# A change to a kernel

A Trainium2 kernel in raw Bass. Each change is traced through the code before it is run; then its result is given, and at the end why.

## The inputs

From the reference program:

~~~python
kernel_name = 'mk_adj_resnorm_d4_adj_r2_85d72c'
~~~

The reference program's inputs, by name, type and shape:

~~~text
x: float32 [8, 1024, 128]
adj: float32 [1024, 1024]
L0_gnn_g_w: float32 [257]
L0_gnn_g_b: float32 []
L0_gnn_weight: float32 [128, 128]
L0_gnn_bias: float32 [128]
L1_gnn_w: float32 [128, 128]
L1_gnn_a_src: float32 [128]
L1_gnn_a_dst: float32 [128]
L2_gnn_Theta1: float32 [640, 128]
L2_gnn_bias: float32 [128]
L3_gnn_weight_1: float32 [128, 128, 7]
~~~

## The kernel

This version passes the check below. Parts that the changes do not touch are left out, as marked.

~~~python
from contextlib import ExitStack
import concourse.bass as bass
from concourse import mybir
ALU = mybir.AluOpType
ACT = mybir.ActivationFunctionType
F32 = mybir.dt.float32
F32R = mybir.dt.float32r
BF16 = mybir.dt.bfloat16
U8 = mybir.dt.uint8
P = 128
S = 2
Q4 = 4
# ... lines 13 to 30 left out
):
    B, N, D = x.shape
    NB = N // P
    PAIRS = B // S
# ... lines 35 to 37 left out
    K_CONV = w_conv.shape[2]
# ... lines 39 to 53 left out
    with ctx:
        def sb(name, shape, dt=F32):
            return ctx.enter_context(nc.sbuf_tensor(name, shape, dt))
        def sem(name):
            return ctx.enter_context(nc.semaphore(name))
        def twice(name, cols):
            with ExitStack() as c:
                plain = c.enter_context(nc.sbuf_tensor(f"{name}_plain", [P, cols], F32))
            return plain, sb(name, [P, cols], F32R)
# ... lines 63 to 73 left out
        ident = sb("ident", [P, P])
# ... lines 75 to 77 left out
        w0 = sb("w0", [P, D + 2])
        w1 = sb("w1", [P, D + 2])
# ... lines 80 to 96 stand in the diff
        att_w_t = shift_t[:, 0, :]
        unwanted_plain, unwanted_r = twice("unwanted", N // 2)
        unwanted = unwanted_plain[:].bitcast(BF16)
        e_sd = sb("e_sd", [P, B, NB, 2])
        e_d2 = sb("e_d2", [P, B, NB])
        e_d8 = sb("e_d8", [P, B, NB])
# ... lines 103 to 122 left out
        RING = 5
        ring = ctx.enter_context(nc.psum_tensor("ring", [P, RING, 512], F32))
# ... lines 125 to 130 stand in the diff
            return (r3, r4)[n // 4][:, (n % 4) * N:(n % 4 + 1) * N]
        theta_all = r3[:, 0:K_CHEB * D].rearrange("p (k o) -> p k o", o=D)
        conv_all = r3[:, N:N + K_CONV * D]
# ... lines 134 to 139 left out
        def x_t0(p):
            return (r5[:], r4[:, 0:2 * N], r5[:], r3[:, 2 * N:4 * N])[p].rearrange("p (s n) -> p s n", s=S)
# ... lines 142 to 178 left out
        place, kinds = {}, []
        def unit(kind, *name):
            place[name] = len(kinds)
            kinds.append(kind)
# ... lines 183 to 189 left out
        def unit_at(ib):
            for half in range(2):
                unit("d", "at", ib, half)
        def unit_turn(p, s):
            for half in range(2):
                unit("a", "turn", p, s, half)
        def unit_head(p, s):
            for g in range(3):
                unit("a", "head", p, s, g)
# ... lines 199 to 224 stand in the diff
                unit("d", "row", p, ib)
                if ib == 5:
                    if p == PAIRS - 1:
                        unit("a", "shift", 1)
# ... lines 229 to 265 left out
        for p in range(PAIRS):
# ... lines 267 to 276 left out
            for ib in range(4, NB):
                unit("d", "z", p, ib)
        for q in range(QUADS):
            for ib in range(NB):
                if last_row(q, ib):
                    unit("d", "f", q, ib, 0)
                    unit("d", "f", q, ib, 1)
# ... lines 284 to 289 stand in the diff
        w0_in = sem("w0_in")
        adj_in = [sem(f"adj_in{n}") for n in range(NB)]
        w_r_in = sem("w_r_in")
        mix_in = sem("mix_in")
        att_in = sem("att_in")
        theta_in = sem("theta_in")
        conv_in = sem("conv_in")
        bias_in = sem("bias_in")
        zeroed = sem("zeroed")
        made = sem("made")
# ... lines 300 to 307 left out
        unit_ready = sem("unit_ready")
        freed = {"a": sem("freed_by_scalar"), "d": sem("freed_by_vector")}
# ... lines 310 to 318 stand in the diff
        h_saved = [sem(f"h_saved{b}") for b in range(B)]
        h_in = [sem(f"h_in{s}") for s in range(S)]
        dst_out = [sem(f"dst_out{b}") for b in range(B)]
        dst_in = [sem(f"dst_in{s}") for s in range(S)]
        shift_ready = sem("shift_ready")
        shift_out = [sem(f"shift_out{b}") for b in range(B)]
        shift_in = [sem(f"shift_in{s}") for s in range(S)]
        tile_free = sem("tile_free")
# ... lines 327 to 363 left out
        def _(sp):
# ... lines 365 to 384 left out
            def spread_shift(b):
                sp.wait_ge(shift_out[b], 16)
                sp.dma_start(shift_both(b % S), shift_row[b].partition_broadcast(P)).then_inc(shift_in[b % S], 16)
            def next_batch(b):
                sp.wait_ge(leaky_done, NB * (b - S + 1))
                spread_shift(b)
                sp.wait_ge(tile_free, NB * (b - S + 1))
                sp.wait_ge(h_saved[b], 16)
                sp.dma_start(h_ext[:, b % S, :, 0:D], h_kept[b]).then_inc(h_in[b % S], 16)
            for s in range(S):
                for half in range(2):
                    sl = slice(half * NB // 2, (half + 1) * NB // 2)
                    sp.dma_start(pair_of(0)[:, sl, s, :], x_v[s][:, sl, :]).then_inc(x0_in[s][half], 16)
# ... lines 398 to 410 stand in the diff
            spread_dst(1)
            keep_h(2)
# ... lines 413 to 436 left out
            shift_to_row(4)
            next_batch(3)
# ... lines 439 to 444 stand in the diff
                if n == 2:
                    sp.wait_ge(plain_in[0], 16)
                    sp.wait_ge(plain_lo_in[0], 16)
                sp.wait_ge(plain_saved[n % 2], 32 * (n // 2 + 1))
                sp.dma_start(at_lo[:, :, n * P:(n + 1) * P].bitcast(F32), plain_cols[1, n]).then_inc(plain_lo_in[n], 16)
# ... lines 450 to 455 stand in the diff
                sp.dma_start(at_lo[:, :, ib * P:(ib + 1) * P].bitcast(F32), at_cols[1, ib]).then_inc(at_in[ib], 16)
            for k in range(2):
                sp.wait_ge(sq_saved[k], 32 * NB)
            for ib in range(NB):
                sp.wait_ge(unit_ready, place["ut", PAIRS - 1, ib // 4, S - 1] + 1)
                sp.dma_start(at_hi[:, :, ib * P:(ib + 1) * P].bitcast(F32), sq_cols[0, ib]).then_inc(at_in[ib], 16)
                sp.dma_start(at_lo[:, :, ib * P:(ib + 1) * P].bitcast(F32), sq_cols[1, ib]).then_inc(at_in[ib], 16)
            def store(q, b0, b1, part=(0, Q4), n=0):
                sp.wait_ge(normed, q * NB + b1 + n)
                for s in range(*part):
                    sp.dma_start(out_v[Q4 * q + s][:, b0:b1, :], xq[q][:, b0:b1, s, :]).then_inc(stored, 16)
# ... lines 467 to 473 left out
        def _(pe):
            begun = [0]
            def bank(*name):
                u = place[name]
                if u >= RING:
                    pe.wait_ge(freed[kinds[u - RING]], order[u - RING])
                return u % RING
            def ready(ins, *name):
                assert begun[0] == place[name], (name, begun[0])
                begun[0] += 1
                ins.then_inc(unit_ready, 1)
# ... lines 485 to 498 left out
            def transposes_adj(ib):
                pe.wait_ge(adj_in[ib], 16)
                for half in range(2):
                    b = bank("at", ib, half)
                    for k in range(4):
                        jb = half * 4 + k
                        last = nc.tensor.transpose(ring[:, b, k * P:(k + 1) * P],
                                                   staged(ib)[:, jb * P:(jb + 1) * P], ident[:])
                    ready(last, "at", ib, half)
            def values(p, batches=range(S)):
                for s in batches:
                    pe.wait_ge(freed["a"], order[place["x", p, s, 1]])
                    for g, (b0, n) in enumerate(GROUPS):
                        b = bank("v", p, s, g)
                        for k in range(n):
# ... lines 514 to 540 stand in the diff
                    pe.wait_ge(freed["d"], order[place["at", ib, 1]])
                b = bank("row", p, ib)
                for jb in range(NB):
                    if ib == 0 and jb % 3 == 0:
                        pe.wait_ge(freed["d"], order[place["v", p, S - 1, jb // 3]])
                    for n, (a, v) in enumerate(((at_hi, v_hi), (at_hi, v_lo), (at_lo, v_hi))):
# ... lines 547 to 560 stand in the diff
                    b = bank("turn", p, s, half)
                    for k in range(4):
                        last = nc.tensor.transpose(ring[:, b, k * P:(k + 1) * P],
                                                   pair_of(p)[:, half * 4 + k, s, :], ident[:])
                    ready(last, "turn", p, s, half)
            def heads(p, s):
                pe.wait_ge(freed["a"], order[place["turn", p, s, 1]])
# ... lines 568 to 573 left out
            def turn_dst(b):
                pe.wait_ge(freed["a"], order[place["head", b // S, b % S, 2]])
# ... lines 576 to 662 left out
            def conv_products_x(p, ib):
# ... lines 664 to 666 left out
                for s in range(S):
                    for n, (lo, w) in enumerate(((0, 0), (1, 0), (0, 1))):
                        nc.tensor.matmul(ring[:, b, s * 2 * D:(s + 1) * 2 * D], x_tt(ib // 2, lo)[:, ib % 2, s, :],
                                         w3_parts[w][:, 0:2 * D], start=(s == 0 and n == 0), stop=False,
                                         skip_group_check=True)
            def conv_products_u(p, ib):
# ... lines 673 to 675 left out
                for s in range(S):
                    for n, (lo, w) in enumerate(((0, 0), (1, 0), (0, 1))):
                        last = nc.tensor.matmul(ring[:, b, s * 2 * D:(s + 1) * 2 * D],
                                                u_tt(s, lo)[:, (ib % 4) * P:(ib % 4 + 1) * P],
                                                w3_parts[w][:, 2 * D:4 * D], start=False, stop=(n == 2),
                                                skip_group_check=True)
# ... lines 682 to 702 left out
            pe.wait_ge(made, 1)
            for s in range(S):
# ... lines 705 to 707 left out
                warm(3)
# ... lines 709 to 764 stand in the diff
                    transposes_x(p + 1, 1)
# ... lines 766 to 785 left out
            for p in range(PAIRS):
                more = p + 1 < PAIRS
# ... lines 788 to 832 left out
        def _(act):
# ... lines 834 to 839 stand in the diff
                    nc.scalar.activation(x_t0(p)[:, s, half * HALF:(half + 1) * HALF], ring[:, u % RING, :], ACT.Copy,
                                         accum_out=x_sum[:, s, half:half + 1]).then_inc(freed["a"], 1)
            def value_high(p, batches=range(S)):
                for s in batches:
                    for g, (b0, n) in enumerate(GROUPS):
                        u = place["v", p, s, g]
                        act.wait_ge(unit_ready, u + 1)
                        nc.scalar.activation(v_hi[:, b0:b0 + n, s, :], v_view(u % RING, n)[:, :, 0:D], ACT.Copy,
                                             scale=w_r[:, 0:1]).then_inc(v_hi_done, 1)
            def copy_small(to, n, *name):
# ... lines 850 to 858 stand in the diff
                    act.wait_ge(unit_ready, u + 1)
                    nc.scalar.activation(at_hi[:, 4 * half:4 * half + 4, ib * P:(ib + 1) * P],
                                         ring[:, u % RING, :].rearrange("p (k c) -> p k c", k=4),
                                         ACT.Copy).then_inc(hi_done, 1)
            def norm0(p, half):
                act.wait_ge(nm0_ready, 2 * p + half + 1)
                for ib in range(4 * half, 4 * half + 4):
                    for s in range(S):
                        blk = pair_of(p)[:, ib, s, :]
                        last = nc.scalar.activation(blk, blk, ACT.Identity, bias=nm0[:, ib, s:s + 1],
                                                    scale=rs0[:, ib, s:s + 1])
# ... lines 870 to 878 left out
            def copy_heads(p, s):
# ... lines 880 to 882 left out
                for g, (b0, n) in enumerate(GROUPS):
                    u = place["head", p, s, g]
                    act.wait_ge(unit_ready, u + 1)
                    src = v_view(u % RING, n)
                    to = h_ext[:, s, b0:b0 + n, 0:D] if p == 0 else h_stage[:, b0:b0 + n, :]
# ... lines 888 to 906 left out
            def norm1(b):
                p, s = b // S, b % S
                act.wait_ge(nm1_ready, b + 1)
                for ib in range(NB):
                    blk = pair_of(p)[:, ib, s, :]
                    last = nc.scalar.activation(blk, blk, ACT.Identity, bias=nm1[:, s, ib:ib + 1],
                                                scale=rs1[:, s, ib:ib + 1])
# ... lines 914 to 934 left out
            def norm2(p, half):
                act.wait_ge(nm2_ready, 2 * p + half + 1)
                for ib in range(4 * half, 4 * half + 4):
                    for s in range(S):
                        blk = pair_of(p)[:, ib, s, :]
                        last = nc.scalar.activation(blk, blk, ACT.Identity, bias=nm2[:, ib, s:s + 1],
                                                    scale=rs2[:, ib, s:s + 1])
# ... lines 942 to 952 left out
            def t3_high(p, t):
                u = place["t3", p, t]
                act.wait_ge(unit_ready, u + 1)
                nc.scalar.activation(x_tt(t, 0).rearrange("p k s d -> p (k s d)"), ring[:, u % RING, :],
                                     ACT.Copy).then_inc(t3_hi_done, 1)
            def w3_high():
                act.wait_ge(w3_ready, 1)
                nc.scalar.activation(w3_parts[0], w3[:].rearrange("p k d -> p (k d)"), ACT.Copy).then_inc(w3_hi_done, 1)
            def conv_high(p, ib):
                u = place["z", p, ib]
                act.wait_ge(unit_ready, u + 1)
                nc.scalar.activation(zq(p // 2, 0)[:, ib, 2 * (p % 2):2 * (p % 2) + 2, :],
                                     ring[:, u % RING, :].rearrange("p (s c) -> p s c", s=S)[:, :, 0:D],
                                     ACT.Copy).then_inc(zq_hi_done, 1)
            col = g_w.rearrange("(n a) -> n a", a=1)
            act.dma_start(w0[:, D:D + 1], col[D:2 * D, :]).then_inc(w0_in, 16)
# ... lines 969 to 974 stand in the diff
                    act.wait_ge(w_r_in, 16)
                value_high(0, (s,))
# ... lines 977 to 983 stand in the diff
                    act.wait_ge(freed["a"], order[u])
                    act.sem_inc(wt_done, 1)
                if ib == 4:
                    copy_small(w1[:, D:D + 2], 2, "wsd")
                    act.wait_ge(freed["a"], order[place["wsd",]])
# ... lines 989 to 991 left out
            for p in range(1, PAIRS):
                value_high(p)
                if p == 1:
                    norm0(0, 0)
# ... lines 996 to 1002 stand in the diff
                copy_turn(p - 1, 0)
# ... lines 1004 to 1043 left out
            for p in range(PAIRS):
                more = p + 1 < PAIRS
# ... lines 1046 to 1052 stand in the diff
                    expo(base + 2)
                for ib in range(NB):
                    high(p, 0, ib)
                if more:
                    for t in HOP_TILES[0]:
                        expo(base + t)
                for ib in range(NB):
                    high(p, 1, ib)
                    if p == 0 and ib == 1:
# ... lines 1062 to 1067 stand in the diff
                if more:
                    norm1(S * p + S)
# ... lines 1070 to 1092 left out
            act.dma_start(out_v[B - 1][:, NB - 1:NB, :], xq[QUADS - 1][:, NB - 1:NB, Q4 - 1, :]).then_inc(stored, 16)
        @block.vector
        def _(dve):
            count = [0]
            def link(ins):
                count[0] += 1
                ins.then_inc(step, 1)
                dve.wait_ge(step, count[0])
            def value_low(p):
                for s in range(S):
                    for g, (b0, n) in enumerate(GROUPS):
                        u = place["v", p, s, g]
                        src = v_view(u % RING, n)
                        dve.wait_ge(v_hi_done, p * 2 * 3 + s * 3 + g + 1)
# ... lines 1107 to 1113 stand in the diff
            def at_low(ib):
                for half in range(2):
                    dve.wait_ge(hi_done, 2 * ib + half + 1)
                    sl = (slice(None), slice(4 * half, 4 * half + 4), slice(ib * P, (ib + 1) * P))
                    nc.vector.tensor_tensor(at_lo[sl], ring[:, place["at", ib, half] % RING, :].rearrange("p (k c) -> p k c", k=4),
                                            at_hi[sl].bitcast(F32), ALU.subtract).then_inc(freed["d"], 1)
# ... lines 1120 to 1147 stand in the diff
                if p > 0 and ib % 4 == 0:
                    dve.wait_ge(nm0_ready, 2 * (p - 1) + ib // 4 + 1)
# ... lines 1150 to 1155 stand in the diff
                    nc.vector.tensor_scalar(e_d2[:, b, :], e_sd[:, b, :, 1], SLOPE, None, ALU.mult)
                    nc.vector.tensor_scalar(e_d8[:, b, :], e_sd[:, b, :, 1], 1.0 - SLOPE, None, ALU.mult)
                for ib in range(b0, b1):
                    count[0] += 1
                    nc.vector.tensor_tensor_reduce(unwanted, mask_n[:, ib, :], dst_bc(b % S), 1.0, 3 * FAR,
                                                   ALU.add, ALU.max, top[:, ib:ib + 1]).then_inc(step, 1)
                    dve.wait_ge(step, count[0])
                if b1 < NB:
                    return
                src = e_sd[:, b, :, 0]
                link(nc.vector.tensor_tensor(z_t[:], src, top[:], ALU.add))
                link(nc.vector.scalar_tensor_tensor(out=m_t[:], in0=z_t[:], scalar=SLOPE, in1=z_t[:],
                                                    op0=ALU.mult, op1=ALU.max))
                nc.vector.tensor_tensor(shift[:, b, 0, :], src, m_t[:], ALU.subtract)
                nc.vector.scalar_tensor_tensor(out=shift[:, b, 1, :], in0=src, scalar=SLOPE, in1=m_t[:],
                                               op0=ALU.mult, op1=ALU.subtract).then_inc(shift_ready, 1)
# ... lines 1172 to 1182 left out
            def attended(b):
                p, s = b // S, b % S
                dve.wait_ge(tile_free, NB * (b + 1))
                for k0, (b0, n) in enumerate(GROUPS):
                    src = att[:, k0, 0:n * (D + 1)].rearrange("p (k c) -> p k c", c=D + 1)
# ... lines 1188 to 1207 left out
            def block_low(jb):
                dve.wait_ge(block_hi_done, jb + 1)
                nc.vector.tensor_tensor(block_lo(jb), block_in(jb), block_hi(jb).bitcast(F32),
                                        ALU.subtract).then_inc(block_lo_done, 1)
            def square_low(u):
                dve.wait_ge(sq_hi_done, u + 1)
                nc.vector.tensor_tensor(square_out(u, 1), ring[:, place["sq", u] % RING, :],
                                        square_out(u, 0).bitcast(F32), ALU.subtract).then_inc(freed["d"], 1)
            def low(p, k, ib):
# ... lines 1217 to 1220 left out
                nc.vector.tensor_tensor(z(k, 1)[:, ib, :], ring[:, u % RING, 0:S * D], z(k, 0)[:, ib, :].bitcast(F32),
                                        ALU.subtract).then_inc(freed["d"], 1)
            def chebyshev(p, ib):
                u = place["h", p, 1, ib]
# ... lines 1225 to 1231 stand in the diff
                for s in range(S):
                    last = nc.vector.bn_stats(stats[:, ib % 2, s, :], pair_of(p)[:, ib, s, :])
                link(last)
# ... lines 1235 to 1239 left out
            def x_low(p):
                dve.wait_ge(x_hi_done, p + 1)
                nc.vector.tensor_tensor(x_split(1), pair_of(p), x_split(0).bitcast(F32), ALU.subtract).then_inc(x_lo_done, 1)
            def u_low(p, half, s):
                dve.wait_ge(u_hi_done, 2 * S * p + S * half + s + 1)
                nc.vector.tensor_tensor(u_tt(s, 1), ring[:, place["ut", p, half, s] % RING, :], u_tt(s, 0).bitcast(F32),
                                        ALU.subtract).then_inc(freed["d"], 1)
# ... lines 1247 to 1251 left out
            def w3_low():
                for b in range(B - S, B):
                    dve.wait_ge(dst_out[b], 16)
                    dve.wait_ge(shift_out[b], 16)
                dve.wait_ge(w3_hi_done, 1)
                nc.vector.tensor_tensor(w3_parts[1], w3[:].rearrange("p k d -> p (k d)"), w3_parts[0].bitcast(F32),
                                        ALU.subtract).then_inc(w3_lo_done, 1)
            def conv_low(p, ib):
                u = place["z", p, ib]
                sl = (slice(None), ib, slice(2 * (p % 2), 2 * (p % 2) + 2), slice(None))
                src = ring[:, u % RING, :].rearrange("p (s c) -> p s c", s=S)
# ... lines 1263 to 1287 left out
            def cheb_weights():
# ... lines 1289 to 1293 left out
                nc.vector.tensor_scalar(w2[:, 0, :], w2[:, 0, :], 2.0, None, ALU.mult).then_inc(w2_ready, 1)
            def conv_weights():
                dve.wait_ge(conv_in, 16)
                cv = conv_all.rearrange("p (o k) -> p k o", k=K_CONV)
                nc.vector.tensor_copy(w3[:, 1, :], cv[:, 0, :])
                for k, to in ((1, 3), (2, 0), (3, 2)):
                    last = nc.vector.tensor_tensor(w3[:, to, :], cv[:, k, :], cv[:, k + 3, :], ALU.add)
# ... lines 1301 to 1333 stand in the diff
                else:
                    maximum(S + 1, 0, 2)
                    block_low(0)
                relation(p, 6)
# ... lines 1338 to 1370 left out
            dve.wait_ge(bias_in, 16)
            for p in range(PAIRS):
                more = p + 1 < PAIRS
# ... lines 1374 to 1376 left out
                if more:
                    for t in HOP_TILES[0]:
# ... lines 1379 to 1385 stand in the diff
                    if more:
                        for t in HOP_TILES.get(ib + 1, ()):
                            scores(base + t)
# ... lines 1389 to 1394 stand in the diff
                        attended_stats(S * p + S + 1)
                    chebyshev(p, ib)
# ... lines 1397 to 1428 left out
        def _(pool):
            count = [0]
            tt = pool.tensor_tensor
            def link(ins):
                count[0] += 1
                ins.then_inc(pool_step, 1)
                pool.wait_ge(pool_step, count[0])
# ... lines 1436 to 1492 left out
            def save_square(u):
                jb, half = u // 2, u % 2
                pool.wait_ge(freed["d"], order[place["sq", u]])
                for k in range(2):
                    pool.dma_start(sq_kept[k, jb, :, half * HALF:(half + 1) * HALF],
                                   square_out(u, k).bitcast(F32)).then_inc(sq_saved[u % 2], 16)
            def weigh(p):
# ... lines 1500 to 1508 stand in the diff
            pool.affine_select(out=ident[:], in_=ident[:], compare_op=ALU.not_equal, fill=1.0,
# ... lines 1510 to 1521 stand in the diff
            for p in range(PAIRS):
# ... lines 1523 to 1531 left out
                if p == PAIRS - 2:
                    pool.wait_ge(unit_ready, place["row", p, NB - 1] + 1)
                    load_block(0)
            pool.wait_ge(unit_ready, place["row", PAIRS - 1, NB - 1] + 1)
# ... lines 1536 to 1585 left out
~~~

## The check

Each version is built for the chip and then run in the instruction-level simulator with its race detector on. The run must end, and the outputs must be finite and agree with the reference within bounds. A version can fail by a data race, a semaphore race, a deadlock, NaN or inf, wrong values, a read of memory that it has not written, or a refusal by the build. The simulator fills memory that was never written with NaN and refuses most reads of bytes that still belong to an earlier tile.

## Change 1, to the kernel above

~~~diff
--- before.py
+++ after.py
@@ -80,17 +80,17 @@
         a_sd = sb("a_sd", [P, 2])
         w_r = sb("w_r", [P, 1])
         gb = sb("gb", [P, 1])
-        g_i = sb("g_i", [P, 1])
         bias0 = sb("bias0", [P, D])
-        bias2 = sb("bias2", [P, D])
         w2 = sb("w2", [P, 3, D])
-        w3 = sb("w3", [P, 4, D])
-        s_j = sb("s_j", [P, NB, S, 1])
+        w3_plain, w3_r = twice("w3", 4 * D)
+        w3 = w3_plain[:].rearrange("p (k d) -> p k d", k=4)
+        s_ij = sb("s_ij", [P, NB, S, 2])
         x_sum = sb("x_sum", [P, S, 2])
-        u_sb = sb("u_sb", [P, S])
-        mix = sb("mix", [P, S, D])
-        row = sb("row", [P, S, D])
-        y_t = row
+        row_plain, row_r = twice("row", S * D)
+        y_t = row_plain[:].rearrange("p (s d) -> p s d", s=S)
+        lhs = sb("lhs", [P, S, 3, 32])
+        fac_r = sb("fac_n", [P, NB * 32], F32R)
+        flags = sb("flags", [P, 2])
         turned, turned_r = twice("turned", 4 * P)
         dst_t = turned[:, 0:S * P].rearrange("p (s c) -> p s c", s=S)
         shift_t = turned[:, S * P:2 * S * P].rearrange("p (s c) -> p s c", s=S)
@@ -125,6 +125,15 @@
         att = ctx.enter_context(nc.psum_tensor("att", [P, 3, 512], F32))
         GROUPS = [(0, 3), (3, 3), (6, 2)]
         TILES = 4
+        RANKS, PLACES = 9, 3 * 32
+        fac_plain = fac_r[:].bitcast(F32)
+        fac_n = fac_plain.rearrange("p (n c) -> p n c", n=NB)
+        fac_nr = fac_r[:].rearrange("p (n c) -> p n c", n=NB)
+        fac_t = w3_r[0:PLACES, 0:3 * P].rearrange("p (g c) -> p g c", g=3)
+        rhs_r = row_r[0:PLACES, :]
+        rhs = rhs_r.bitcast(F32)
+        bias2 = lhs[:].rearrange("p s g c -> p (s g c)")[:, 0:D]
+        lhs_rows = lhs[:, :, :, 0:RANKS].rearrange("p s g (a b) -> p s g a b", b=3)
         def pair_of(p):
             return xq[p // 2][:, :, 2 * (p % 2):2 * (p % 2) + 2, :]
         def staged(n):
@@ -199,26 +208,21 @@
         for s in range(S):
             unit_x(0, s)
             unit_v(0, (s,))
-        unit("d", "mix", 0)
         for ib in range(4):
             unit_at(ib)
-        for ib in range(0, NB, 2):
+        for ib in range(NB):
             unit("d", "row", 0, ib)
-            unit("d", "row", 0, ib + 1)
-            if ib == 0:
+            if ib == 2:
                 unit("a", "wt")
-                unit_at(4)
-            if ib == 2:
+            if ib == 3:
                 unit("a", "wsd")
-                unit_at(5)
-                unit_at(6)
-            if ib == 4:
-                unit_at(7)
+            if 2 <= ib < 6:
+                unit_at(ib + 2)
+            if ib == 5:
                 unit_x(1, 0)
         unit_x(1, 1)
         for p in range(1, PAIRS):
             unit_v(p)
-            unit("d", "mix", p)
             if p > 1:
                 unit("a", "dst", S * p - S - 1)
             for ib in range(NB):
@@ -284,6 +288,7 @@
                 else:
                     unit("d", "f", q, ib)
         order = [kinds[:u + 1].count(kinds[u]) for u in range(len(kinds))]
+        PARTS = (1, 1, 2, 2)
         HOP_TILES = {0: (3, 4), 1: (5, 6), 2: (7,), 4: (8, 9), 5: (10, 11), 6: (12, 13), 7: (14, 15)}
         x0_in = [[sem(f"x0_in{s}{half}") for half in range(2)] for s in range(S)]
         x_in = [sem(f"x_in{p}") for p in range(PAIRS)]
@@ -310,9 +315,17 @@
         v_hi_done = sem("v_hi_done")
         z_ready = sem("z_ready")
         u_ready = sem("u_ready")
-        u_copied = sem("u_copied")
+        prepared = sem("prepared")
+        flagged = sem("flagged")
+        bias_made = sem("bias_made")
+        fac_made = sem("fac_made")
+        fac_turned = sem("fac_turned")
+        fac_done = sem("fac_done")
+        lhs_begun = sem("lhs_begun")
+        lhs_made = sem("lhs_made")
         sum_ready = sem("sum_ready")
-        sum_done = sem("sum_done")
+        rhs_hi_done = sem("rhs_hi_done")
+        rhs_done = sem("rhs_done")
         mv0_ready = sem("mv0_ready")
         nm0_ready = sem("nm0_ready")
         norm0_done = sem("norm0_done")
@@ -398,13 +411,11 @@
             sp.wait_ge(x0_in[1][0], 16)
             for n in range(NB):
                 sp.dma_start(staged(n), adj_v[n]).then_inc(adj_in[n], 16)
-            sp.dma_start(bias2[:], b_cheb.partition_broadcast(P)).then_inc(bias_in, 16)
             for p in range(1, PAIRS):
                 load_x(p)
             sp.wait_ge(mask_made, NB)
             sp.wait_ge(unit_ready, place["row", 0, NB - 1] + 1)
             sp.dma_start(theta_all, theta.rearrange("(k f) o -> f k o", f=D)).then_inc(theta_in, 16)
-            sp.dma_start(conv_all, w_conv.rearrange("i o k -> i (o k)")).then_inc(conv_in, 16)
             dst_to_row(0)
             spread_dst(0)
             dst_to_row(1)
@@ -439,6 +450,8 @@
             spread_dst(7)
             shift_to_row(5)
             shift_to_row(6)
+            sp.wait_ge(sum_ready, PAIRS)
+            sp.dma_start(bias2, b_cheb.partition_broadcast(P)).then_inc(bias_in, 16)
             sp.wait_ge(at_saved, 32 * NB)
             for n in range(NB):
                 sp.wait_ge(unit_ready, place["sq", 2 * NB - 2 + n // 4] + 1)
@@ -450,6 +463,8 @@
             shift_to_row(7)
             for b in range(2 * S, B):
                 next_batch(b)
+            sp.wait_ge(tile_free, NB * B)
+            sp.dma_start(conv_all, w_conv.rearrange("i o k -> i (o k)")).then_inc(conv_in, 16)
             for ib in range(NB):
                 sp.wait_ge(unit_ready, place["h", PAIRS - 1, 1, ib] + 1)
                 sp.dma_start(at_hi[:, :, ib * P:(ib + 1) * P].bitcast(F32), at_cols[0, ib]).then_inc(at_in[ib], 16)
@@ -514,27 +529,33 @@
                             last = nc.tensor.matmul(v_view(b, n)[:, k, :], x_t0(p)[:, s, (b0 + k) * P:(b0 + k + 1) * P],
                                                     w0[:], start=True, stop=True)
                         ready(last, "v", p, s, g)
-            def input_sums(p):
-                b = bank("mix", p)
-                pe.wait_ge(freed["a"], order[place["x", p, S - 1, 1]])
-                for s in range(S):
-                    for half in range(2):
-                        last = nc.tensor.matmul(ring[:, b, s * D:(s + 1) * D],
-                                                x_sum[:, s, half:half + 1].to_broadcast([P, P]), w0[:, 0:D],
-                                                start=(half == 0), stop=(half == 1))
-                ready(last, "mix", p)
+            def turn_factors(p):
+                pe.wait_ge(fac_made, p + 1)
+                if p > 0:
+                    pe.wait_ge(fac_done, p)
+                for g in range(3):
+                    n = min(3, NB - 3 * g) * 32
+                    last = nc.tensor.transpose(att[0:n, 2, g * P:(g + 1) * P],
+                                               fac_plain[:, 3 * g * 32:3 * g * 32 + n], ident[:])
+                last.then_inc(fac_turned, 1)
             def weighted_inputs(p):
                 pe.wait_ge(z_ready, p + 1)
                 for s in range(S):
-                    for n in range(4):
+                    for n in range(PARTS[p]):
                         last = nc.tensor.matmul(att[:, 0, s:s + 1], weighted(p)[:, s, n, :], h_ext[:, 0, 0, D:D + 1],
-                                                start=(n == 0), stop=(n == 3))
+                                                start=(n == 0), stop=(n == PARTS[p] - 1))
                 last.then_inc(u_ready, 1)
-            def weighted_sums(p):
-                pe.wait_ge(u_copied, p + 1)
+            def other_factor(p):
+                pe.wait_ge(bias_made, 1)
+                if p > 0:
+                    pe.wait_ge(rhs_done, p)
+                to = att[0:PLACES, 1, 0:S * D].rearrange("p (s d) -> p s d", s=S)
+                nc.tensor.matmul(to, ident[:, 0:PLACES], bias0[:].unsqueeze(1).broadcast_to([P, S, D]),
+                                 start=True, stop=False, skip_group_check=True)
+                pe.wait_ge(lhs_made, p + 1)
                 for s in range(S):
-                    last = nc.tensor.matmul(att[:, 1, s * D:(s + 1) * D],
-                                            u_sb[:, s:s + 1].to_broadcast([P, P]), w0[:, 0:D], start=True, stop=True)
+                    last = nc.tensor.matmul(to[:, s, :], lhs[:, s, :, :].rearrange("p g c -> p (g c)"), w0[:, 0:D],
+                                            start=False, stop=True, skip_group_check=True)
                 last.then_inc(sum_ready, 1)
             def relation_hop(p, ib):
                 if p == 0:
@@ -547,14 +568,14 @@
                         nc.tensor.matmul(ring[:, b, 0:S * D], a[:, jb, ib * P:(ib + 1) * P],
                                          v[:, jb, :, :].rearrange("p s d -> p (s d)"),
                                          start=(jb == 0 and n == 0), stop=False)
-            def relation_mix(p, ib):
+            def rank_one(p, ib):
                 b = place["row", p, ib] % RING
                 if ib == 0:
-                    pe.wait_ge(freed["d"], order[place["mix", p]])
-                for s in range(S):
-                    last = nc.tensor.matmul(ring[:, b, s * D:(s + 1) * D], x_t0(p)[:, s, ib * P:(ib + 1) * P],
-                                            mix[:, s, :], start=False, stop=(s == S - 1))
-                ready(last, "row", p, ib)
+                    pe.wait_ge(fac_done, p + 1)
+                    pe.wait_ge(rhs_done, p + 1)
+                rows = slice(32 * (ib % 3), 32 * (ib % 3) + RANKS)
+                ready(nc.tensor.matmul(ring[:, b, 0:S * D], fac_t[rows, ib // 3, :], rhs_r[rows, :],
+                                       start=False, stop=True), "row", p, ib)
             def turn(p, s):
                 for half in range(2):
                     pe.wait_ge(norm0_done, 2 * p + half + 1)
@@ -709,56 +730,57 @@
                 if s == 0:
                     pe.wait_ge(w0_in, 48)
                 values(0, (s,))
-            input_sums(0)
             for ib in range(4):
                 transposes_adj(ib)
-            for ib in range(0, NB, 2):
+            relation_hop(0, 0)
+            turn_factors(0)
+            relation_hop(0, 1)
+            weighted_inputs(0)
+            other_factor(0)
+            relation_hop(0, 2)
+            for ib in range(3):
+                rank_one(0, ib)
+            pe.wait_ge(att_in, 48)
+            ready(nc.tensor.transpose(ring[:, bank("wt"), 0:P], w1[:, 0:D], ident[:]), "wt")
+            transposes_adj(4)
+            for ib in range(3, NB):
                 relation_hop(0, ib)
-                relation_hop(0, ib + 1)
-                if ib == 0:
-                    weighted_inputs(0)
-                relation_mix(0, ib)
-                relation_mix(0, ib + 1)
-                if ib == 0:
-                    pe.wait_ge(att_in, 48)
-                    ready(nc.tensor.transpose(ring[:, bank("wt"), 0:P], w1[:, 0:D], ident[:]), "wt")
-                    weighted_sums(0)
-                    transposes_adj(4)
-                if ib == 2:
+                rank_one(0, ib)
+                if ib == 3:
                     pe.wait_ge(wt_done, 1)
                     ready(nc.tensor.matmul(ring[:, bank("wsd"), 0:2], att_w_t, a_sd[:], start=True, stop=True), "wsd")
-                    transposes_adj(5)
-                    transposes_adj(6)
-                if ib == 4:
-                    transposes_adj(7)
+                if ib < 6:
+                    transposes_adj(ib + 2)
+                if ib == 5:
                     transposes_x(1, 0)
             transposes_x(1, 1)
             for p in range(1, PAIRS):
                 values(p)
-                input_sums(p)
                 if p > 1:
                     turn_dst(S * p - S - 1)
-                for ib in range(0, 6, 2):
+                for ib in range(4):
                     relation_hop(p, ib)
-                    relation_hop(p, ib + 1)
-                    if ib == 2:
-                        weighted_inputs(p)
-                    relation_mix(p, ib)
-                    relation_mix(p, ib + 1)
-                    if ib == 2:
-                        weighted_sums(p)
+                    if ib == 1:
+                        turn_factors(p)
+                weighted_inputs(p)
+                other_factor(p)
+                relation_hop(p, 4)
+                for ib in range(5):
+                    rank_one(p, ib)
+                relation_hop(p, 5)
+                rank_one(p, 5)
                 if p == PAIRS - 1:
                     turn_shift(1)
                 turn(p - 1, 0)
                 relation_hop(p, 6)
-                relation_mix(p, 6)
+                rank_one(p, 6)
                 if p == 1:
                     pe.wait_ge(wsd_done, 1)
                 heads(p - 1, 0)
                 if p + 1 < PAIRS:
                     transposes_x(p + 1, 0)
                 relation_hop(p, 7)
-                relation_mix(p, 7)
+                rank_one(p, 7)
                 turn_dst(S * p - S)
                 turn(p - 1, 1)
                 if p + 1 < PAIRS:
@@ -834,6 +856,8 @@
             def copy_x(p, s):
                 if p == 1 and s == 0:
                     act.wait_ge(mask_made, NB // 2 + 2)
+                if p > 0 and s == 0:
+                    act.wait_ge(lhs_begun, p)
                 for half in range(2):
                     u = place["x", p, s, half]
                     act.wait_ge(unit_ready, u + 1)
@@ -850,9 +874,13 @@
                 u = place[name]
                 act.wait_ge(unit_ready, u + 1)
                 nc.scalar.activation(to, ring[:, u % RING, 0:n], ACT.Copy).then_inc(freed["a"], 1)
-            def copy_weighted(p):
-                act.wait_ge(u_ready, p + 1)
-                nc.scalar.activation(u_sb[:], att[:, 0, 0:S], ACT.Copy).then_inc(u_copied, 1)
+            def copy_factors(p):
+                act.wait_ge(fac_turned, p + 1)
+                nc.scalar.activation(fac_t[:, 0:2, :], att[0:PLACES, 2, 0:2 * P].rearrange("p (g c) -> p g c", g=2), ACT.Copy)
+                nc.scalar.activation(fac_t[0:64, 2, :], att[0:64, 2, 2 * P:3 * P], ACT.Copy).then_inc(fac_done, 1)
+            def rhs_high(p):
+                act.wait_ge(sum_ready, p + 1)
+                nc.scalar.activation(rhs_r, att[0:PLACES, 1, 0:S * D], ACT.Copy).then_inc(rhs_hi_done, 1)
             def at_high(ib):
                 for half in range(2):
                     u = place["at", ib, half]
@@ -969,6 +997,14 @@
             act.dma_start(w0[:, D + 1:D + 2], col[0:D, :]).then_inc(w0_in, 16)
             act.dma_start(w0[:, 0:D], w_rel).then_inc(w0_in, 16)
             act.dma_start(w_r[:], g_w[2 * D:2 * D + 1].partition_broadcast(P)).then_inc(w_r_in, 16)
+            places = ident[:, 0:PLACES].rearrange("p (g c) -> p g c", g=3)[:, :, 0:RANKS]
+            some = unwanted_plain[:, 0:RANKS].rearrange("p (g c) -> p g c", g=3)
+            act.wait_ge(made, 1)
+            nc.scalar.activation(some, places.rearrange("p g (a b) -> p g a b", b=3)[:, :, :, 2], ACT.Copy,
+                                 accum_out=flags[:, 0:1]).then_inc(flagged, 1)
+            act.wait_ge(flagged, 1)
+            nc.scalar.activation(some, places[:, :, 6:9], ACT.Copy, scale=-1.0,
+                                 accum_out=flags[:, 1:2]).then_inc(flagged, 1)
             for s in range(S):
                 copy_x(0, s)
                 if s == 0:
@@ -977,7 +1013,11 @@
             for ib in range(NB):
                 at_high(ib)
                 if ib == 3:
-                    copy_weighted(0)
+                    act.wait_ge(mix_in, 32)
+                    act.wait_ge(flagged, 2)
+                    nc.scalar.activation(bias0[:], bias0[:], ACT.Copy, scale=flags[:, 0:1]).then_inc(bias_made, 1)
+                    copy_factors(0)
+                    rhs_high(0)
                     u = place["wt",]
                     act.wait_ge(unit_ready, u + 1)
                     nc.scalar.activation(att_w_t, ring[:, u % RING, 0:P], ACT.Copy).then_inc(freed["a"], 1)
@@ -996,7 +1036,8 @@
                 if p > 1:
                     copy_dst(S * p - S - 1)
                 norm0(p - 1, 1)
-                copy_weighted(p)
+                copy_factors(p)
+                rhs_high(p)
                 if p == PAIRS - 1:
                     block_high(0)
                     copy_shift(1)
@@ -1046,7 +1087,6 @@
                 base = S * NB * (p + 1)
                 if not more:
                     x_high(0)
-                    w3_high()
                 for t in range(NB // 2):
                     copy_t("t", p, t)
                 if p == 0:
@@ -1062,6 +1102,8 @@
                         copy_shift(B - 1)
                     if p > 0 and ib == 2:
                         norm2(p - 1, 1)
+                    if not more and ib == 5:
+                        w3_high()
                     if more:
                         for t in HOP_TILES.get(ib + 1, ()):
                             expo(base + t)
@@ -1107,7 +1149,7 @@
                         nc.vector.scalar_tensor_tensor(
                             out=v_lo[:, b0:b0 + n, s, :], in0=src[:, :, 0:D], scalar=w_r[:, 0:1],
                             in1=v_hi[:, b0:b0 + n, s, :].bitcast(F32), op0=ALU.mult, op1=ALU.subtract)
-                        nc.vector.tensor_copy(s_j[:, b0:b0 + n, s, :], src[:, :, D + 1:D + 2]).then_inc(freed["d"], 1)
+                        nc.vector.tensor_copy(s_ij[:, b0:b0 + n, s, :], src[:, :, D:D + 2]).then_inc(freed["d"], 1)
             def mask_plain(n):
                 dve.wait_ge(adj_in[n], 16)
                 nc.vector.tensor_scalar(mask_n[:, n, :], staged(n), 0.0, FAR, ALU.is_le, ALU.mult).then_inc(mask_made, 1)
@@ -1120,28 +1162,44 @@
             def mask_turned(jb):
                 nc.vector.tensor_scalar(mask_t[:, jb, :], at_hi[:, jb, :].bitcast(F32), 0.0, None,
                                         ALU.is_le).then_inc(mask_t_made, 1)
-            def mixes(p):
-                u = place["mix", p]
-                dve.wait_ge(unit_ready, u + 1)
-                src = ring[:, u % RING, 0:S * D].rearrange("p (s d) -> p s d", s=S)
-                for t in range(S):
-                    nc.vector.scalar_tensor_tensor(out=mix[:, t, :], in0=src[:, t, :], scalar=g_i[:, 0:1],
-                                                   in1=ident[:], op0=ALU.mult, op1=ALU.add)
-                nc.vector.scalar_tensor_tensor(out=row[:], in0=src, scalar=gb[:, 0:1],
-                                               in1=bias0[:].unsqueeze(1).broadcast_to([P, S, D]),
-                                               op0=ALU.mult, op1=ALU.add).then_inc(freed["d"], 1)
-            def sums(p):
-                dve.wait_ge(freed["d"], order[place["mix", p]])
-                dve.wait_ge(sum_ready, p + 1)
-                nc.vector.tensor_tensor(row[:], att[:, 1, 0:S * D].rearrange("p (s d) -> p s d", s=S), row[:],
-                                        ALU.add).then_inc(sum_done, 1)
-                dve.wait_ge(sum_done, p + 1)
-            def relation(p, ib):
+            def factors(p):
+                s_i = s_ij[:, :, :, 0]
+                dve.wait_ge(freed["d"], order[place["v", p, S - 1, 2]])
+                if p == 0:
+                    dve.wait_ge(prepared, 1)
+                else:
+                    dve.wait_ge(fac_turned, p)
+                link(nc.vector.tensor_copy(fac_nr[:, :, 0:2], s_i))
+                nc.vector.tensor_tensor(fac_nr[:, :, 3:5], s_i, fac_n[:, :, 0:2], ALU.subtract)
+                nc.vector.tensor_copy(fac_nr[:, :, 6:8], fac_n[:, :, 0:2]).then_inc(fac_made, 1)
+                dve.wait_ge(freed["a"], order[place["x", p, S - 1, 1]])
+                if p > 0:
+                    dve.wait_ge(sum_ready, p)
+                for s in range(S):
+                    half = [x_sum[:, s, k:k + 1].unsqueeze(1).broadcast_to([P, 3, 3]) for k in range(2)]
+                    last = nc.vector.tensor_tensor(lhs_rows[:, s, :, :, s], half[0], half[1], ALU.add)
+                last.then_inc(lhs_begun, 1)
+            def row_factors(p):
+                dve.wait_ge(mix_in, 32)
+                dve.wait_ge(lhs_begun, p + 1)
+                dve.wait_ge(u_ready, p + 1)
+                for s in range(S):
+                    last = nc.vector.scalar_tensor_tensor(
+                        out=lhs_rows[:, s, :, :, 2], in0=lhs_rows[:, s, :, :, s], scalar=gb[:, 0:1],
+                        in1=att[:, 0, s:s + 1].unsqueeze(1).broadcast_to([P, 3, 3]), op0=ALU.mult, op1=ALU.add)
+                last.then_inc(lhs_made, 1)
+            def other_factor(p):
+                dve.wait_ge(flagged, 2)
+                dve.wait_ge(rhs_hi_done, p + 1)
+                nc.vector.scalar_tensor_tensor(out=rhs_r, in0=rhs, scalar=flags[0:PLACES, 1:2],
+                                               in1=att[0:PLACES, 1, 0:S * D], op0=ALU.mult, op1=ALU.add).then_inc(rhs_done, 1)
+            def relation_add(p, ib):
                 u = place["row", p, ib]
                 dve.wait_ge(unit_ready, u + 1)
                 nc.vector.tensor_tensor(pair_of(p)[:, ib, :, :], ring[:, u % RING, 0:S * D].rearrange("p (s d) -> p s d", s=S),
-                                        row[:], ALU.add).then_inc(freed["d"], 1)
-                dve.wait_ge(freed["d"], order[u])
+                                        pair_of(p)[:, ib, :, :], ALU.add).then_inc(freed["d"], 1)
+            def relation_stats(p, ib):
+                dve.wait_ge(freed["d"], order[place["row", p, ib]])
                 for s in range(S):
                     last = nc.vector.bn_stats(stats[:, ib % 2, s, :], pair_of(p)[:, ib, s, :])
                 link(last)
@@ -1150,6 +1208,9 @@
                 for s in range(S):
                     last = nc.vector.bn_aggr(mv0[:, ib, s, :], stats[:, ib % 2, s, :])
                 last.then_inc(mv0_ready, 1)
+            def relation(p, ib):
+                relation_add(p, ib)
+                relation_stats(p, ib)
             def maximum(b, b0, b1):
                 if b0 == 0:
                     dve.wait_ge(dst_in[b % S], 16 * (b // S + 1))
@@ -1225,7 +1286,7 @@
                 blk = pair_of(p)[:, ib, :, :].rearrange("p s d -> p (s d)")
                 dve.wait_ge(unit_ready, u + 1)
                 nc.vector.tensor_tensor(y_t[:], ring[:, u % RING, 0:S * D].rearrange("p (s d) -> p s d", s=S),
-                                        bias2[:].unsqueeze(1).broadcast_to([P, S, D]), ALU.add).then_inc(freed["d"], 1)
+                                        bias2.unsqueeze(1).broadcast_to([P, S, D]), ALU.add).then_inc(freed["d"], 1)
                 dve.wait_ge(freed["d"], order[u])
                 link(nc.vector.scalar_tensor_tensor(out=blk, in0=y_t[:].rearrange("p s d -> p (s d)"), scalar=0.0,
                                                     in1=blk, op0=ALU.max, op1=ALU.add))
@@ -1301,33 +1362,50 @@
                 last.then_inc(w3_ready, 1)
             dve.wait_ge(w_r_in, 16)
             value_low(0)
-            dve.wait_ge(made, 1)
-            dve.wait_ge(mix_in, 48)
-            mixes(0)
+            factors(0)
             for ib in range(4):
                 at_low(ib)
-            mask_plain(0)
-            sums(0)
-            for ib in range(NB):
-                relation(0, ib)
-                for n in {1: (4,), 3: (5, 6), 5: (7,)}.get(ib, ()):
-                    at_low(n)
-                if ib < NB - 1:
-                    mask_plain(ib + 1)
+            for n in range(3):
+                mask_plain(n)
+            row_factors(0)
+            other_factor(0)
+            for ib in range(3):
+                relation_add(0, ib)
+            at_low(4)
+            for ib in range(3):
+                relation_stats(0, ib)
+            for ib in range(3, NB):
+                mask_plain(ib)
+                relation_add(0, ib)
+                if ib < 6:
+                    at_low(ib + 2)
+                relation_stats(0, ib)
             for p in range(1, PAIRS):
                 value_low(p)
-                mixes(p)
+                factors(p)
                 if p == 1:
-                    for jb in range(NB):
+                    for jb in range(NB - 1):
                         mask_turned(jb)
+                    row_factors(p)
+                    other_factor(p)
+                    mask_turned(NB - 1)
+                elif p == PAIRS - 2:
+                    maximum(0, 0, 7)
+                    row_factors(p)
+                    other_factor(p)
                 else:
-                    maximum(S * (p - 2), 0, 7 if p == PAIRS - 2 else NB)
-                sums(p)
-                for ib in range(6):
-                    relation(p, ib)
+                    maximum(S, 0, 5)
+                    row_factors(p)
+                    maximum(S, 5, 6)
+                    other_factor(p)
+                    maximum(S, 6, NB)
+                for ib in range(5):
+                    relation_add(p, ib)
+                for ib in range(5):
+                    relation_stats(p, ib)
+                relation(p, 5)
                 if p == 1:
                     cheb_weights()
-                    conv_weights()
                 elif p == PAIRS - 2:
                     maximum(0, 7, NB)
                     maximum(1, 0, 1)
@@ -1379,7 +1457,6 @@
                         scores(base + t)
                 else:
                     x_low(0)
-                    w3_low()
                 for ib in range(NB):
                     if more and ib == 3:
                         attended(S * p + S)
@@ -1389,6 +1466,10 @@
                     low(p, 1, ib)
                     if more and ib == 4:
                         attended_stats(S * p + S)
+                    if not more and ib == 3:
+                        conv_weights()
+                    if not more and ib == 6:
+                        w3_low()
                 for ib in range(NB):
                     if more and ib == 0:
                         attended(S * p + S + 1)
@@ -1500,9 +1581,13 @@
                 pool.wait_ge(freed["d"], order[place["v", p, S - 1, 2]])
                 part = weighted(p)
                 for s in range(S):
-                    last = tt(part[:, s, :, :], pair_of(p)[:, :, s, :], s_j[:, :, s, :].to_broadcast([P, NB, D]), ALU.mult)
-                link(last)
-                tt(part[:, :, 0:4, :], part[:, :, 0:4, :], part[:, :, 4:NB, :], ALU.add).then_inc(z_ready, 1)
+                    last = tt(part[:, s, :, :], pair_of(p)[:, :, s, :], s_ij[:, :, s, 1:2].to_broadcast([P, NB, D]), ALU.mult)
+                n = NB
+                while n > PARTS[p]:
+                    link(last)
+                    n //= 2
+                    last = tt(part[:, :, 0:n, :], part[:, :, 0:n, :], part[:, :, n:2 * n, :], ALU.add)
+                last.then_inc(z_ready, 1)
             pool.memset(h_ext[:, :, :, D:D + 1], 1.0)
             pool.memset(ident[:], 0.0).then_inc(zeroed, 1)
             pool.wait_ge(zeroed, 1)
@@ -1510,12 +1595,14 @@
                                base=0, pattern=[[-1, P]], channel_multiplier=1).then_inc(made, 1)
             pool.memset(eps_t[:], EPS)
             pool.memset(half_t[:], -0.5)
+            pool.memset(lhs[:], 0.0)
+            pool.memset(fac_plain, 0.0)
             link(pool.memset(minus_t[:], -1.0))
-            col = g_w.rearrange("(n a) -> n a", a=1)
+            pool.memset(fac_n[:, :, 2:3], 1.0)
+            pool.memset(fac_n[:, :, 8:9], 1.0).then_inc(prepared, 1)
             pool.wait_ge(x0_in[1][0], 16)
             pool.dma_start(gb[:], g_b.rearrange("(a b) -> a b", a=1)[0].partition_broadcast(P)).then_inc(mix_in, 16)
             pool.dma_start(bias0[:], b_rel.partition_broadcast(P)).then_inc(mix_in, 16)
-            pool.dma_start(g_i[:], col[D:2 * D, :]).then_inc(mix_in, 16)
             pool.dma_start(w1[:, 0:D], w_att).then_inc(att_in, 16)
             pool.dma_start(a_sd[:, 0:1], a_src.rearrange("(n a) -> n a", a=1)).then_inc(att_in, 16)
             pool.dma_start(a_sd[:, 1:2], a_dst.rearrange("(n a) -> n a", a=1)).then_inc(att_in, 16)
~~~

### Trace

1. Hunks in order.
 - Buffers: `g_i`, `u_sb`, `mix` go. `w3` and `row` become plain/F32R pairs. `s_ij`, `lhs`, `fac_r`, `flags` are new.
 - Views: `fac_t` lies in `w3_r`, `rhs_r` in `row_r`, `bias2` in `lhs`.
 - Units: `mix` goes; rows 0..2 of pair 0 come before `wt`.
 - Semaphores: prepared, flagged, bias_made, fac_*, lhs_*, rhs_*.
 - SP: the `bias2` and `conv_all` loads move late.
 - PE: `turn_factors` (att bank 2), `weighted_inputs` (bank 0), `other_factor` (bank 1), `rank_one` (ring).
 - ACT: flags, scaled bias, `copy_factors`, `rhs_high`; `w3_high` moves.
 - DVE: `factors`, `row_factors`, `other_factor`, split relation, moved conv weights.
 - Pool: a folding loop in `weigh`, new memsets, `mix_in` reaches 32.

2. Space. Removed: 4+512+64+8+1024 = 1612 bytes per partition. Added: 128+768+1024+8 = 1928. Growth is 316 bytes; no total can be formed.

3. Does the algebra survive? In each 32-column block, `fac_n` holds hi(s_i) at 0:2, one at 2, lo at 3:5, zero at 5, hi at 6:8, one at 8. `lhs_rows[:, s, :, a, s]` is the x sum and column 2 is sum*gb+u; the other batch's column stays zero from the memset. `flags[:,0]` is 1 on places 2, 5, 8 of each group, so `ident[:,0:96]` against the scaled `bias0` adds the bias to the rank-2 rows only. `flags[:,1]` is -1 on places 6..8, so `other_factor` leaves the rounded value for a=0,1 and value minus hi for a=2. Products: hi*hi + lo*hi + hi*lo. The identity part of the old `mix` is now the in-place add of `pair_of(p)`. s_i is column D of the v bank, filled from `col[D:2*D]`, which was `g_i`. The values agree.

4. Shapes. `turn_factors`: n = 96, 96, 64; `copy_factors` copies 96 rows for g=0,1 and 64 for g=2. `rank_one` at ib=0 uses rows 0:9 of group 0, ib=5 rows 64:73 of group 1, ib=7 rows 32:41 of group 2: all written. Both operands start at the same partition in {0,32,64}. `fac_t` needs 384 of 512 columns with D=128. PE reads `fac_plain` as F32, and `fac_t` and `rhs_r` get F32R writes by ACT and DVE, so no F32R matmul reads an unrounded producer.

5. Who initialises? Pool memsets `lhs` and `fac_plain`, then `link` waits, then the ones with `prepared`. Each core handles its own partitions in order. DVE waits `prepared` before its first write. `some` writes `unwanted` twice on ACT, ordered by `flagged`; DVE waits `flagged` at 2 before any `maximum`. Closed.

6. Ring, pair 0. Let r be row0's unit. r..r+2 rows, r+3 wt, r+4/5 at4, r+6 row3, r+7 wsd, r+8/9 at5, r+10 row4, r+11/12 at6, r+13 row5, r+14/15 at7. PE emits the same order. DVE frees row0,1,2, at4, row3, at5, row4, at6, row5, at7, matching `order`. `at4` second half needs row0 freed: `relation_add(0,0)` precedes `at_low(4)`. at5 first half needs wt, freed by ACT after `rhs_high(0)`. row7 follows row5 and row6 normally.

7. Ring, p>0: hops 0..4 hold all five banks. Row4 needs the unit before row0: last `v` (p=1) or `dst` (p>1). `value_low` and `copy_dst` both precede. Hop 5 needs row0 freed, after `rank_one` 0..4 and the DVE adds. No cycle.

8. Can the factor stage deadlock at p=0? `other_factor(0)` on PE needs `bias_made` (ACT after `at_high(3)`) and `lhs_made` (DVE after three masks needing only `adj_in`). `u_ready` comes from PE's earlier `weighted_inputs`, fed by Pool. `mix_in` receives exactly 2*16=32 and both waits use 32. Nothing loops.

9. Reuse across pairs. `fac_r` rewritten after `fac_turned >= p`. `fac_t` rewritten after `turn_factors(p)`, which PE runs after `rank_one(p-1,7)`; matmuls complete in program order as the Trainium skill's TensorE page states. `rhs_r` is rewritten after `sum_ready p+1`, also later on PE. Bank 1 is rewritten after `rhs_done p`; ACT's read is covered by DVE's `rhs_hi_done` wait. Bank 0: DVE's read is covered by `lhs_made`. Bank 2: `fac_done p`. `x_sum` is rewritten after `lhs_begun p`; `lhs` after `sum_ready p`. `s_ij` was read by Pool before `z_ready`, which DVE reached through `u_ready`.

10. Is the in-place add racing Pool's read of `pair_of(p)`? `weigh` → `z_ready` → `u_ready` → `lhs_made` → `sum_ready` → `rhs_done` → `rank_one` → `unit_ready`. Ordered. `relation_stats` waits for its own add through `freed["d"]`.

11. Accumulation: in bank 1 the bias matmul starts and covers both s regions; later ones use start=False. The PSUM page's rule that a start clears the whole bank's bits does no harm, since only one start occurs. In bank 0, s=1's start comes after s=0's group has ended. The fold loop for PARTS=1 gives n=4,2,1, for 2 gives 4,2, with a `link` before each.

12. Late loads. `bias2` DMA waits `sum_ready 4`, after every DVE write and PE read of `lhs`. DVE waits `bias_in` before the hop loop while SP must first pass `shift_to_row(6)`; `copy_shift(B-1)` stands at p==0, ib==1 in ACT's hop loop, so only shift 7 is shown that late. The lines placing `maximum(6)` are left out.

13. `conv_all` waits `tile_free` 64; attention for b=7 belongs to p=2, so it is met before p=3's `conv_weights` at ib 3. Then `w3_high` at ib 5 and `w3_low` at ib 6 follow, each behind its producer. `fac_t` is dead by then. The homes of `x_split` and `w3_parts`, and PE's conv waits, are left out.

14. Weighing: no printed line gives a fault. The riskiest new access is `rhs_high(p)` overwriting `rhs_r`, closed by `act.wait_ge(sum_ready, p + 1)`. The leftover risk is the late `bias2`/`conv_all` placement against unseen lines. The forecast is a pass.

Verdict before the run: it passes the check (chance of passing: 77 in 100).

### Result

The version passed the check.

## Why change 1 passed

A near version read memory that it had not written, or went out of bounds:

~~~text
RuntimeError: Attempt to read data for sbuf tensor fac_n_plain (id: 43) accessed memory that's potentially conflicting with
  - fac_n (line 56, 
~~~

From that version to this one:

~~~diff
--- before.py
+++ after.py
@@ -90,5 +90,5 @@
         y_t = row_plain[:].rearrange("p (s d) -> p s d", s=S)
         lhs = sb("lhs", [P, S, 3, 32])
-        fac_plain, fac_r = twice("fac_n", NB * 32)
+        fac_r = sb("fac_n", [P, NB * 32], F32R)
         flags = sb("flags", [P, 2])
         turned, turned_r = twice("turned", 4 * P)
@@ -127,9 +127,10 @@
         TILES = 4
         RANKS, PLACES = 9, 3 * 32
-        fac_n = fac_plain[:].rearrange("p (n c) -> p n c", n=NB)
+        fac_plain = fac_r[:].bitcast(F32)
+        fac_n = fac_plain.rearrange("p (n c) -> p n c", n=NB)
         fac_nr = fac_r[:].rearrange("p (n c) -> p n c", n=NB)
         fac_t = w3_r[0:PLACES, 0:3 * P].rearrange("p (g c) -> p g c", g=3)
-        rhs = row_plain[0:PLACES, :]
         rhs_r = row_r[0:PLACES, :]
+        rhs = rhs_r.bitcast(F32)
         bias2 = lhs[:].rearrange("p s g c -> p (s g c)")[:, 0:D]
         lhs_rows = lhs[:, :, :, 0:RANKS].rearrange("p s g (a b) -> p s g a b", b=3)
@@ -1596,5 +1597,5 @@
             pool.memset(half_t[:], -0.5)
             pool.memset(lhs[:], 0.0)
-            pool.memset(fac_plain[:], 0.0)
+            pool.memset(fac_plain, 0.0)
             link(pool.memset(minus_t[:], -1.0))
             pool.memset(fac_n[:, :, 2:3], 1.0)
~~~

The easiest place to break was the name under which bytes are read. `twice` closes the plain tensor's context before it allocates the F32R one, so the pair shares bytes under two names. In the near version, DVE wrote the rounded factors through `fac_nr`, a view of `fac_n`, while `fac_n[:, :, 0:2]` and PE's `fac_plain[...]` read them as `fac_n_plain`. The message refuses a read of `fac_n_plain` because it conflicts with `fac_n`. The read is likely DVE's subtract or copy of `fac_n[:, :, 0:2]`, as these come first.

Here `fac_r = sb("fac_n", [P, NB * 32], F32R)` is the only owner. `fac_plain = fac_r[:].bitcast(F32)` supplies Pool's memsets, DVE's reads and PE's transposes, so every write and read carries one name. `rhs = rhs_r.bitcast(F32)` does the same for the value that ACT writes to `rhs_r` and DVE reads back. The near version read that through `row_plain`, which would likely be refused next (not run).

The rule comes from the message and the check's statement on an earlier tile's bytes. Order is a separate matter: `fac_made`, `fac_turned`, `fac_done`, `sum_ready`, `rhs_hi_done` and `rhs_done` chain the writers and readers.

On a chip. No chip run of this version is shown, and a pass in the simulator leaves that open.

The trace in hindsight. Steps 8 to 10 carried the forecast: they follow the semaphores from `fac_turned` to `rhs_done` and the reuse across pairs. Recounts hold: 1928 - 1612 = 316 bytes, ring units r to r+15, and `tile_free` at 8 * 8 = 64. The gap is in steps 4 and 5: they check rounded producers and memsets, yet never ask under which tensor name `fac_n` and `rhs` are read, which is where the near version failed. Step 14 names the overwrite of `rhs_r` as riskiest, not its read-back name. Steps 12 and 13 leaned on left-out lines for the late `bias2` and `conv_all` loads; the pass settles those doubts for the simulator.

To carry over. When a change adds buffers through a helper that gives two tensors the same bytes, check for each read that the last write used the same tensor; a bitcast view of the one owner keeps the name, the paired tensor does not.
